# A change to a kernel

A Trainium2 kernel in Tile for eight cores. Each change is traced through the code before it is run; then its result is given, and at the end why.

## The reference

~~~python
import numpy as np
import jax
import jax.numpy as jnp
def _softmax(x, axis=-1):
    return jax.nn.softmax(x, axis=axis)
def _gelu(x):
    return jax.nn.gelu(x, approximate=True)
def _silu(x):
    return jax.nn.silu(x)
def _sigmoid(x):
    return jax.nn.sigmoid(x)
def _layernorm(x, axis=-1, eps=1e-05):
    m = jnp.mean(x, axis=axis, keepdims=True)
    v = jnp.var(x, axis=axis, keepdims=True)
    return (x - m) / jnp.sqrt(v + eps)
def _scatter_add(tgt, idx, src, axis=0):
    return tgt.at[idx].add(src)
def _segment_sum(src, seg, n):
    return jax.ops.segment_sum(src, seg, n)
kernel_name = 'mk_adj_resnorm_d2_adj_r2_8fed75'
def setup_float32(seed: int=0):
    np.random.seed(seed)
    _w = jnp.asarray
    def _rec_inputs():
        import jax
        import jax.numpy as jnp
        _gk = jax.random.key(0)
        x = -0.0005207 + 1.001 * jax.random.normal(jax.random.fold_in(_gk, 1), (8192, 128), jnp.float32)
        _a = jax.random.bernoulli(jax.random.fold_in(_gk, 2), 0.000976562, (8192, 8192))
        _a = jnp.logical_or(_a, jnp.eye(8192, dtype=bool))
        _af = _a.astype(jnp.float32)
        _af = _af * jax.random.uniform(jax.random.fold_in(_gk, 3), (8192, 8192), jnp.float32, 0.05, 1)
        adj = _af
        return (x, adj)
    x, adj = _rec_inputs()
    def _L0_gnn_setup():
        import jax, jax.numpy as jnp
        import numpy as np
        IN_DIM = 128
        OUT_DIM = 128
        N = 8192
        key = jax.random.key(0)
        k_x, k_adj, k_w, k_b = jax.random.split(key, 4)
        x = jax.random.normal(k_x, (N, IN_DIM), dtype=jnp.float32)
        adj = jax.random.uniform(k_adj, (N, N), dtype=jnp.float32)
        bound = 1.0 / np.sqrt(2 * IN_DIM)
        W = jax.random.uniform(k_w, (OUT_DIM, 2 * IN_DIM), dtype=jnp.float32, minval=-bound, maxval=bound)
        b = jax.random.uniform(k_b, (OUT_DIM,), dtype=jnp.float32, minval=-bound, maxval=bound)
        return {'x': x, 'adj': adj, 'W': W, 'b': b}
    _L0_gnn_all = _L0_gnn_setup()
    _L0_gnn_in = {k: v for k, v in _L0_gnn_all.items() if k in ('W', 'b')}
    del _L0_gnn_all
    def _L1_gnn_setup():
        import jax, jax.numpy as jnp
        import numpy as np
        ALPHA = 0.1
        N, F = (8192, 128)
        key = jax.random.key(0)
        k1, k2, k3 = jax.random.split(key, 3)
        x = jax.random.normal(k1, (N, F), dtype=jnp.float32)
        adj = jax.random.uniform(k2, (N, N), dtype=jnp.float32)
        h = jax.random.normal(k3, (N, F), dtype=jnp.float32)
        return {'x': x, 'adj': adj, 'h': h}
    _L1_gnn_all = _L1_gnn_setup()
    _L1_gnn_in = {k: v for k, v in _L1_gnn_all.items() if k in ('h',)}
    del _L1_gnn_all
    return {'x': x, 'adj': adj, 'L0_gnn_W': _L0_gnn_in['W'], 'L0_gnn_b': _L0_gnn_in['b'], 'L1_gnn_h': _L1_gnn_in['h']}
def reference_float32(x, adj, L0_gnn_W, L0_gnn_b, L1_gnn_h):
    import jax
    import jax.numpy as jnp
    def _L0_gnn_ref(x, adj, W, b):
        import jax, jax.numpy as jnp
        import numpy as np
        IN_DIM = 128
        OUT_DIM = 128
        N = 8192
        h_N = jnp.matmul(adj, x)
        h_cat = jnp.concatenate([x, h_N], axis=-1)
        out = jnp.maximum(jnp.einsum('nd,od->no', h_cat, W) + b, 0.0)
        return out
    def _L1_gnn_ref(x, adj, h):
        import jax, jax.numpy as jnp
        import numpy as np
        ALPHA = 0.1
        N, F = (8192, 128)
        return (1.0 - ALPHA) * (adj @ x) + ALPHA * h
    x = _layernorm(x + _L0_gnn_ref(x, adj, L0_gnn_W, L0_gnn_b), axis=-1)
    x = _layernorm(x + _L1_gnn_ref(x, adj, L1_gnn_h), axis=-1)
    return x
_drawn_inputs = setup_float32
def setup_float32(seed=0):
    import zlib
    import numpy as np
    out = dict(_drawn_inputs(seed))
    spreads = {}
    factors = {}
    for name, (base, spread) in spreads.items():
        noise = np.random.default_rng([zlib.crc32(name.encode()), seed]).standard_normal(out[name].shape)
        drawn = base * np.exp(spread * noise) if base else spread * noise
        out[name] = jnp.asarray(drawn.astype(out[name].dtype))
    for name, factor in factors.items():
        out[name] = (out[name] * factor).astype(out[name].dtype)
    return out
def setup_inputs():
    return {k: jnp.asarray(v).astype(jnp.bfloat16) for k, v in setup_float32(0).items()}
def reference(**inputs):
    out = reference_float32(**{k: v.astype(jnp.float32) for k, v in inputs.items()})
    return jax.tree.map(lambda v: v.astype(jnp.bfloat16), out)
~~~

## The kernel

This version passes the check below.

~~~python
from collections import deque
from concourse import bass, mybir
from concourse.masks import make_identity
FP = mybir.dt.float32
BF = mybir.dt.bfloat16
ALU = mybir.AluOpType
ACT = mybir.ActivationFunctionType
ENG = mybir.EngineType
GROUPS = [list(range(8))]
EPS = 1e-5
NQ = 8
FG = ((0, 1), (2, 3), (4, 5), (6,), (7,))
BANK = ((0, 0), (0, 1), (1, 0), (1, 1), (2, 0), (2, 1), (1, 2), (3, 0))
FGOF = {q: g for g, qs in enumerate(FG) for q in qs}
HN = 4
PREFETCH = 3
MM = 0.066
X1_WAIT, X1_LAST = 5.8, 3.8
def pace():
    t, ts = 4.0, []
    for n in range(4 * NQ):
        ts.append(t)
        t += 3.2 if n < 3 else 1.6
        if n > 8 and n % 4 == 0:
            t += 0.75
    return ts
def input_shard_spec():
    return {
        "adj": (("core_a", "core_b"), None),
        "L1_gnn_h": (("core_a", "core_b"), None),
    }
def kernel(tc, ins, outs):
    nc = tc.nc
    x, adj, W, b, h = (ins[k] for k in ("x", "adj", "L0_gnn_W", "L0_gnn_b", "L1_gnn_h"))
    out = outs[0]
    pid = nc.sync.partition_id()
    blk = pid // 2
    half = pid % 2
    apid = nc.scalar.partition_id()
    with (
        tc.sbuf_pool(name="const", bufs=1) as cpool,
        tc.sbuf_pool(name="wk", bufs=2) as wk,
        tc.psum_pool(name="pacc", bufs=1) as pacc,
        tc.manual_schedule(engines={ENG.PE, ENG.DVE, ENG.Activation, ENG.SP, ENG.Pool}),
    ):
        idb = cpool.tile([128, 128], BF, name="idb")
        make_identity(nc, idb[:])
        ones = cpool.tile([1, 128], BF, name="ones")
        nc.gpsimd.memset(ones[:], 1.0)
        mhalf = cpool.tile([128, 2], FP, name="mhalf")
        nc.gpsimd.memset(mhalf[:], -0.5)
        epst = cpool.tile([128, 1], FP, name="epst")
        nc.gpsimd.memset(epst[:], EPS)
        warm = cpool.tile([128, 1], FP, name="warm")
        nc.scalar.activation(warm[:], epst[:], ACT.Sqrt, bias=epst[:])
        wsb = cpool.tile([128, 256], BF, name="wsb")
        bsb = cpool.tile([1, 128], BF, name="bsb")
        xown = cpool.tile([128, 8, 128], BF, name="xown")
        wT = cpool.tile([128, 2, 128], BF, name="wT")
        xT = cpool.tile([128, 8, 128], BF, name="xT", tag="xT")
        adjT = [cpool.tile([128, 32, 128], FP, name=f"adjT{q}") for q in range(NQ)]
        x1all = [cpool.tile([128, 8, 128], BF, name=f"x1all{q}") for q in range(NQ)]
        x1t = cpool.tile([128, 8, 128], FP, name="x1t")
        adjv = adj[:, :].rearrange("(p b k) (a g m) -> b k a g p m", p=128, b=2, a=4, g=4)
        xv = x[:, :].rearrange("(a p k) d -> a p k d", a=4, k=16)
        hv = h[:, :].rearrange("(p b k) d -> b p k d", b=2, k=8)
        def ln_stats(y, n):
            st = wk.tile([128, n, 6], FP, name=f"st{n}")
            mv = wk.tile([128, n, 2], FP, name=f"mv{n}")
            for k in range(n):
                nc.vector.bn_stats(st[:, k, :], y[:, k, :])
            for k in range(n):
                nc.vector.bn_aggr(mv[:, k, :], st[:, k, :])
            return mv
        def ln_norm_pool(y, mv, dst, n):
            rs = wk.tile([128, n, 1], FP, name=f"rs{n}")
            nc.gpsimd.tensor_scalar(rs[:], mv[:, :, 1:2], EPS, None, ALU.add)
            nc.gpsimd.tensor_tensor(rs[:], rs[:], mhalf[:, 0:n].unsqueeze(2), ALU.pow)
            for k in range(n):
                nc.gpsimd.tensor_scalar(dst[:, k, :], y[:, k, :], mv[:, k, 0:1], rs[:, k, :], ALU.subtract, ALU.mult)
        def ln_norm(y, mv, dst, n):
            rs = wk.tile([128, n, 1], FP, name=f"rs{n}")
            nc.scalar.activation(rs[:], mv[:, :, 1:2], ACT.Sqrt, bias=epst[:])
            nc.vector.reciprocal(rs[:], rs[:])
            for k in range(n):
                nc.vector.tensor_scalar(dst[:, k, :], y[:, k, :], mv[:, k, 0:1], rs[:, k, :], ALU.subtract, ALU.mult)
        acc = [pacc.tile([128, 4, 128], FP, name=f"acc{i}") for i in range(4)]
        def blockT(q, a, kk):
            return adjT[q][:, a * 8 + kk // 2, :].bitcast(BF).rearrange("p (i e) -> p e i", e=2)[:, kk % 2, :]
        scr = acc[3][:, 3, :]
        wps = [pacc.tile([128, 4, 128], FP, name=f"wp{i}") for i in range(2)]
        todo = sorted(((rc, kc, a) for rc in range(NQ) for kc in range(NQ) for a in range(4)),
                      key=lambda u: (FGOF[u[0]], u[1], u[0], u[2]))
        started, laid, avail = set(), set(), {}
        clk = {"pe": 0.0}
        def l1_mm(rc, kc, a):
            bank, i = BANK[rc]
            for r in (2 * a, 2 * a + 1):
                nc.tensor.matmul(acc[bank][:, i, :], lhsT=blockT(rc, a, 8 * (r % 2) + kc),
                                 rhs=x1all[kc][:, r, :], start=bank not in started,
                                 stop=(kc == NQ - 1 and r == 7), skip_group_check=True)
                started.add(bank)
            clk["pe"] += 2 * MM
        def l1_until(t, most=1000):
            while clk["pe"] < t and most:
                most -= 1
                u = next((u for u in todo if (u[0], u[2]) in laid and clk["pe"] >= avail.get(u[1], 1e9)), None)
                if u is None:
                    nxt = min((v for v in avail.values() if v > clk["pe"]), default=t)
                    clk["pe"] = min(t, nxt)
                else:
                    todo.remove(u)
                    l1_mm(*u)
        st8 = {}
        def send(cc, i, dst, mine):
            inc = cc.remote_dma_broadcast_einops(dst, mine, remote_sem=cc.sems[i], repeat="R p f -> S p R f")
            cc.wait_inc(cc.sems[i], inc, acquire=[dst])
        def epi_a(q):
            y = wk.tile([128, 1, 128], FP, name="y1")
            nc.vector.scalar_tensor_tensor(y[:, 0, :], wps[q // 4][:, q % 4, :], 0.0, xown[:, q, :], ALU.max, ALU.add)
            st8["ln"] = (y, ln_stats(y, 1))
        def epi_b(q):
            x1 = wk.tile([128, 1, 128], BF, name="x1")
            (ln_norm if q == NQ - 1 else ln_norm_pool)(*st8["ln"], x1, 1)
            send(st8["cc"], q, x1all[q][:], x1[:, 0, :])
            if q < HN:
                nc.gpsimd.tensor_copy(x1t[:, q, :], x1[:, 0, :])
            else:
                nc.gpsimd.tensor_add(x1t[:, q, :], x1t[:, q, :], x1[:, 0, :])
        ov = out[:, :].rearrange("(a p b k) d -> b p a (k d)", a=4, b=2, k=8)
        ogs = [cpool.tile([128, 8, len(qs), 128], BF, name=f"og{g}") for g, qs in enumerate(FG)]
        with (
            tc.sbuf_pool(name="xp", bufs=1) as xpool,
            tc.sbuf_pool(name="nat", bufs=4) as npool,
            tc.collective(replica_groups=GROUPS, shared_outs=[t[:] for t in (*x1all, *ogs)], sems=NQ + len(FG)) as cc,
        ):
            st8["cc"] = cc
            nats = deque()
            def load_x(a):
                nc.sync.dma_start(out=xall[:, a].rearrange("p k d -> p (k d)"),
                                  in_=xv[a].rearrange("p k d -> p (k d)"))
            def load(n):
                if n >= 4 * NQ:
                    return
                q, a = n // 4, n % 4
                if n < 4:
                    load_x(n)
                nt = npool.tile([128, 4, 512], BF, name="nat")
                nc.sync.dma_start(
                    out=nt[:],
                    in_=adjv[bass.ds(half, 1), q, a].rearrange("b g (c v) m -> (b g) c v m", v=4))
                nats.append(nt)
                if n == 2:
                    nc.sync.dma_start(out=wsb[:], in_=W[:, :])
                    nc.sync.dma_start(out=bsb[:], in_=b[:].unsqueeze(0))
                if n == 16:
                    hsb = st8["hsb"] = cpool.tile([128, 8, 128], BF, name="hsb", tag="xT")
                    nc.sync.dma_start(out=hsb[:].rearrange("p k d -> p (k d)"),
                                      in_=hv[bass.ds(half, 1)].rearrange("b p k d -> p (b k d)"))
            xall = xpool.tile([128, 4, 16, 128], BF, name="xall")
            for n in range(PREFETCH):
                load(n)
            ts = pace()
            def dummy(k):
                for _ in range(k):
                    nc.tensor.matmul(scr, lhsT=idb[:], rhs=idb[:], start=True, stop=True)
            later = {}
            for n in range(4 * NQ):
                q, a = n // 4, n % 4
                if a == 0:
                    hps = pacc.tile([128, 128], FP, name="hps", tag="hps", bufs=2)
                load(n + PREFETCH)
                nt = nats.popleft()
                nc.vector.transpose(
                    adjT[q][:, a * 8:a * 8 + 8, :].rearrange("p s (t v) -> p v s t", v=4),
                    nt[:].bitcast(FP).rearrange("p v (t s) -> p v s t", s=8))
                l1_until(ts[n])
                if n == 3:
                    nc.scalar.copy(xown[:].rearrange("p k d -> p (k d)"),
                                   xall[:].rearrange("p a k d -> p (a k d)")[:, bass.ds(apid * 1024, 1024)])
                    for gg in range(2):
                        px = acc[gg][:].rearrange("p k d -> p (k d)").bitcast(BF).rearrange("p (k d) -> p k d", k=8)
                        for k in range(4):
                            nc.tensor.transpose(px[:, k, :], xown[:, gg * 4 + k, :], idb[:])
                        nc.scalar.copy(xT[:, gg * 4:(gg + 1) * 4, :], px[:, 0:4, :])
                if n == 2:
                    pw = acc[2][:].rearrange("p k d -> p (k d)").bitcast(BF).rearrange("p (k d) -> p k d", k=8)
                    for k in range(2):
                        nc.tensor.transpose(pw[:, k, :], wsb[:, k * 128:(k + 1) * 128], idb[:])
                    nc.scalar.copy(wT[:], pw[:, 0:2, :])
                if n < 5:
                    dummy(14 if n else 60)
                for kk in range(16):
                    nc.tensor.matmul(hps[:], lhsT=xall[:, a, kk, :], rhs=blockT(q, a, kk),
                                     start=(a == 0 and kk == 0), stop=(a == 3 and kk == 15))
                clk["pe"] = max(clk["pe"], ts[n]) + 16 * MM
                laid.add((q, a))
                if n == 18:
                    hsb = st8["hsb"]
                    nc.vector.scalar_tensor_tensor(x1t[:, 0:HN, :], hsb[:, 0:HN, :], 0.1, x1t[:, 0:HN, :],
                                                   ALU.mult, ALU.add)
                    nc.scalar.mul(x1t[:, HN:, :], hsb[:, HN:, :], 0.1)
                for act in later.pop(n, ()):
                    act()
                if n in (3, 4):
                    i = n - 3
                    for k in range(4):
                        o = wps[i][:, k, :]
                        nc.tensor.matmul(o, lhsT=ones[:], rhs=bsb[:], start=k == 0, stop=False, skip_group_check=True)
                    for k in range(4):
                        o = wps[i][:, k, :]
                        nc.tensor.matmul(o, lhsT=xT[:, 4 * i + k, :], rhs=wT[:, 0, :], start=False, stop=False,
                                         skip_group_check=True)
                if a == 3:
                    hT = wk.tile([128, 128], BF, name="hT")
                    nc.scalar.copy(hT[:], hps[:])
                    l1_until(clk["pe"] + 0.3)
                    nc.tensor.matmul(wps[q // 4][:, q % 4, :], lhsT=hT[:], rhs=wT[:, 1, :],
                                     start=False, stop=True, skip_group_check=True)
                    clk["pe"] += 0.1
                    avail[q] = clk["pe"] + (X1_WAIT if q < NQ - 1 else X1_LAST)
                    later[n + 1] = [lambda q=q: epi_a(q)]
                    later[n + 2] = [lambda q=q: epi_b(q)]
            for n in sorted(later):
                for act in later[n]:
                    act()
            l1_until(avail[NQ - 1])
            for g, qs in enumerate(FG):
                n, k0 = len(qs), qs[0]
                for u in [u for u in todo if u[0] in qs]:
                    l1_mm(*u)
                y = wk.tile([128, n, 128], FP, name=f"y{n}")
                nc.vector.scalar_tensor_tensor(y[:], acc[BANK[k0][0]][:, BANK[k0][1]:BANK[k0][1] + n, :], 0.9, x1t[:, k0:k0 + n, :],
                                               ALU.mult, ALU.add)
                mv = ln_stats(y, n)
                o = wk.tile([128, n, 128], BF, name=f"o{n}")
                ln_norm(y, mv, o, n)
                og = ogs[g]
                send(cc, NQ + g, og[:].rearrange("p r k d -> p r (k d)"), o[:].rearrange("p k d -> p (k d)"))
                for bb in range(2):
                    nc.sync.dma_start(out=ov[bb, :, :, k0 * 128:(k0 + n) * 128],
                                      in_=og[:].rearrange("p (a b) k d -> b p a (k d)", b=2)[bb])
~~~

## The check

Each version is built for the chip and then run in the instruction-level simulator with its race detector on. The run must end, and the outputs must be finite and agree with the reference within bounds. A version can fail by a data race, a semaphore race, a deadlock, NaN or inf, wrong values, a read of memory that it has not written, or a refusal by the build. The simulator fills memory that was never written with NaN and refuses most reads of bytes that still belong to an earlier tile. Tile gives a tile its slot at its first write; tiles of one tag take their slots in the order in which the code first writes them, while other ready work may be reordered; a deadlock over slots is found when the kernel is built.

## Change 1, to the kernel above

~~~diff
--- before.py
+++ after.py
@@ -15,14 +15,17 @@
 HN = 4
 PREFETCH = 3
 MM = 0.066
-X1_WAIT, X1_LAST = 5.8, 3.8
+X1_WAIT, X1_LAST = 6.6, 3.8
 def pace():
     t, ts = 4.0, []
     for n in range(4 * NQ):
+        if n:
+            t += 3.2 if n < 4 else 1.55
+            if n > 4 and n % 4 == 1:
+                t += 0.73
+            if n == 17:
+                t += 0.8
         ts.append(t)
-        t += 3.2 if n < 3 else 1.6
-        if n > 8 and n % 4 == 0:
-            t += 0.75
     return ts
 def input_shard_spec():
     return {
@@ -51,6 +54,8 @@
         nc.gpsimd.memset(mhalf[:], -0.5)
         epst = cpool.tile([128, 1], FP, name="epst")
         nc.gpsimd.memset(epst[:], EPS)
+        eps2 = cpool.tile([128, 1], FP, name="eps2")
+        nc.gpsimd.memset(eps2[:], EPS / 0.81)
         warm = cpool.tile([128, 1], FP, name="warm")
         nc.scalar.activation(warm[:], epst[:], ACT.Sqrt, bias=epst[:])
         wsb = cpool.tile([128, 256], BF, name="wsb")
@@ -78,9 +83,9 @@
             nc.gpsimd.tensor_tensor(rs[:], rs[:], mhalf[:, 0:n].unsqueeze(2), ALU.pow)
             for k in range(n):
                 nc.gpsimd.tensor_scalar(dst[:, k, :], y[:, k, :], mv[:, k, 0:1], rs[:, k, :], ALU.subtract, ALU.mult)
-        def ln_norm(y, mv, dst, n):
+        def ln_norm(y, mv, dst, n, eps=None):
             rs = wk.tile([128, n, 1], FP, name=f"rs{n}")
-            nc.scalar.activation(rs[:], mv[:, :, 1:2], ACT.Sqrt, bias=epst[:])
+            nc.scalar.activation(rs[:], mv[:, :, 1:2], ACT.Sqrt, bias=(eps or epst)[:])
             nc.vector.reciprocal(rs[:], rs[:])
             for k in range(n):
                 nc.vector.tensor_scalar(dst[:, k, :], y[:, k, :], mv[:, k, 0:1], rs[:, k, :], ALU.subtract, ALU.mult)
@@ -97,7 +102,7 @@
             bank, i = BANK[rc]
             for r in (2 * a, 2 * a + 1):
                 nc.tensor.matmul(acc[bank][:, i, :], lhsT=blockT(rc, a, 8 * (r % 2) + kc),
-                                 rhs=x1all[kc][:, r, :], start=bank not in started,
+                                 rhs=x1all[kc][:, r, :], start=bank not in started and rc != 7,
                                  stop=(kc == NQ - 1 and r == 7), skip_group_check=True)
                 started.add(bank)
             clk["pe"] += 2 * MM
@@ -128,7 +133,18 @@
             else:
                 nc.gpsimd.tensor_add(x1t[:, q, :], x1t[:, q, :], x1[:, 0, :])
         ov = out[:, :].rearrange("(a p b k) d -> b p a (k d)", a=4, b=2, k=8)
-        ogs = [cpool.tile([128, 8, len(qs), 128], BF, name=f"og{g}") for g, qs in enumerate(FG)]
+        ogs = [cpool.tile([128, 8, 2, 128], BF, name=f"og{g}") for g in range(4)]
+        def leave(g, o):
+            n, k0 = len(FG[g]), FG[g][0]
+            og = ogs[min(g, 3)]
+            i = k0 % 2
+            send(st8["cc"], NQ + g, og[:, :, i:i + n, :].rearrange("p r k d -> p r (k d)"),
+                 o[:].rearrange("p k d -> p (k d)"))
+            k0 -= i
+            for bb in range(2):
+                if i + n == 2:
+                    nc.sync.dma_start(out=ov[bb, :, :, k0 * 128:(k0 + 2) * 128],
+                                      in_=og[:].rearrange("p (a b) k d -> b p a (k d)", b=2)[bb])
         with (
             tc.sbuf_pool(name="xp", bufs=1) as xpool,
             tc.sbuf_pool(name="nat", bufs=4) as npool,
@@ -188,7 +204,7 @@
                     for k in range(2):
                         nc.tensor.transpose(pw[:, k, :], wsb[:, k * 128:(k + 1) * 128], idb[:])
                     nc.scalar.copy(wT[:], pw[:, 0:2, :])
-                if n < 5:
+                if n < 4:
                     dummy(14 if n else 60)
                 for kk in range(16):
                     nc.tensor.matmul(hps[:], lhsT=xall[:, a, kk, :], rhs=blockT(q, a, kk),
@@ -218,7 +234,7 @@
                     nc.tensor.matmul(wps[q // 4][:, q % 4, :], lhsT=hT[:], rhs=wT[:, 1, :],
                                      start=False, stop=True, skip_group_check=True)
                     clk["pe"] += 0.1
-                    avail[q] = clk["pe"] + (X1_WAIT if q < NQ - 1 else X1_LAST)
+                    avail[q] = clk["pe"] + (X1_WAIT - 1.2 * (q == 0) if q < NQ - 1 else X1_LAST)
                     later[n + 1] = [lambda q=q: epi_a(q)]
                     later[n + 2] = [lambda q=q: epi_b(q)]
             for n in sorted(later):
@@ -227,16 +243,21 @@
             l1_until(avail[NQ - 1])
             for g, qs in enumerate(FG):
                 n, k0 = len(qs), qs[0]
+                if g == len(FG) - 1:
+                    nc.vector.tensor_scalar(acc[3][:, 0, :], x1t[:, 7, :], 1 / 0.9, None, ALU.mult)
                 for u in [u for u in todo if u[0] in qs]:
                     l1_mm(*u)
+                if g == len(FG) - 1:
+                    y = acc[3][:, 0:1, :]
+                    mv = ln_stats(y, 1)
+                    o = wk.tile([128, 1, 128], BF, name="o1")
+                    ln_norm(y, mv, o, 1, eps2)
+                    leave(g, o)
+                    continue
                 y = wk.tile([128, n, 128], FP, name=f"y{n}")
                 nc.vector.scalar_tensor_tensor(y[:], acc[BANK[k0][0]][:, BANK[k0][1]:BANK[k0][1] + n, :], 0.9, x1t[:, k0:k0 + n, :],
                                                ALU.mult, ALU.add)
                 mv = ln_stats(y, n)
                 o = wk.tile([128, n, 128], BF, name=f"o{n}")
                 ln_norm(y, mv, o, n)
-                og = ogs[g]
-                send(cc, NQ + g, og[:].rearrange("p r k d -> p r (k d)"), o[:].rearrange("p k d -> p (k d)"))
-                for bb in range(2):
-                    nc.sync.dma_start(out=ov[bb, :, :, k0 * 128:(k0 + n) * 128],
-                                      in_=og[:].rearrange("p (a b) k d -> b p a (k d)", b=2)[bb])
+                leave(g, o)
~~~

### Trace

1. Hunks in order.
   - `X1_WAIT` becomes 6.6 and `pace()` is rewritten. These are build-time numbers that place matmuls in PE order.
   - `eps2` is a [128,1] fp32 constant holding EPS/0.81.
   - `ln_norm` gains `eps`.
   - `l1_mm`: `start` is now never true for rc 7 (bank `acc[3]`, slot 0).
   - `ogs`: four tiles [128,8,2,128] replace five. `leave` sends into a slice and stores once a pair is complete.
   - The dummies drop out at n = 4. They write `scr = acc[3][:, 3, :]`.
   - `avail[0]` takes 1.2 off the new `X1_WAIT`.
   - Tail: for g = 4, a VectorE write of x1t/0.9 goes into `acc[3][:, 0, :]`, then the matmuls run, then the statistics read PSUM directly.

2. Pacing. ts = 4.0, 7.2, 10.4, 13.6, then n=4: 15.15, n=5: 15.15+1.55+0.73 = 17.43, and n=17 gets a further 0.8. The last, n=31, is 15.15 + 27·1.55 + 7·0.73 + 0.8 = 62.91. Does a different order break a data dependency? `l1_until` only picks units whose `(rc, a)` is in `laid` and whose kc has an `avail`. `avail[q]` is set at n = 4q+3, while the send of `x1all[q]` is traced at n = 4q+5. Could a unit with kc=q be traced before that send? For q=0, hT is at n=3. `clk` is about 13.6+1.06+0.3+0.1 = 15.06, so avail[0] = 15.06+5.4 = 20.5. The send is traced in trip 5. `l1_until(ts[5])` goes only to 17.43 and `l1_until(ts[6])` to 18.98, both below 20.5. For n=7 the target is 20.53 and the send is already traced. This closes on the numbers.

3. A middle q, say q=3: hT at n=15. `clk` is at least ts[15]+1.4, and avail adds 6.6. `l1_until(ts[17])` reaches ts[15]+1.55+1.55+0.73+0.8 = ts[15]+4.63, which is below ts[15]+8. For q=7 the leftover `later` entries are flushed before `l1_until(avail[NQ - 1])`. Each kc is therefore sent before it is read.

4. `eps2` is written by `nc.gpsimd.memset(eps2[:], EPS / 0.81)` before any read. `(eps or epst)` picks `eps2` only for the last group. The algebra: with y' = y/0.9, var' = var/0.81, and eps scales the same way, so the normalised value is unchanged. It is correct provided PSUM holds A + x1t/0.9.

5. `ogs` sizes: before, 8·(2+2+2+1+1)·128 elements; now 8·8·128. The total is the same. Indices by g: g=0,1,2 have i=0, n=2 and store columns k0·128 to (k0+2)·128. g=3 has k0=6, i=0, n=1 and does not store. g=4 has k0=7, i=1, `og = ogs[3]`, and `k0 -= i` gives 6, so columns 768 to 1024 are stored. All columns are covered once.

6. Are both halves of `ogs[3]` landed before the store? Each `send` uses its own semaphore (`cc.sems[11]`, `cc.sems[12]`; 13 exist) and `wait_inc(..., acquire=[dst])` on its own half. The store reads the whole tile after both acquires and so depends on both. The halves are disjoint in bytes. No race appears.

7. Operand legality of the tail. `nc.vector.tensor_scalar(acc[3][:, 0, :], x1t[:, 7, :], ...)` writes fp32 to PSUM from SBUF, which is legal. `bn_stats` reads one PSUM input. The final subtract/multiply has one PSUM tensor and [P,1] scalars from SBUF. Tag `o1` is the one g=3 uses, with the same shape and two buffers. `x1t[:, 7, :]` was completed by `epi_b(7)`, flushed earlier.

8. PSUM engine order in bank 3: the PE dummies, the VectorE seed, the PE matmuls and the VectorE reads all touch one tile, so they are serialised. No collision.

9. Does the seed survive the first accumulating matmul? The bits of `acc[3]` columns 0..127 decide. Earlier PE writers of that bank are the dummies: `nc.tensor.matmul(scr, ..., start=True, stop=True)`, with `scr` in columns 384..511, for n = 0..3. The Trainium skill's PSUM page states that a `first_mm` matmul clears the bits of the whole 2 KiB bank over the quadrants it writes, and then sets them only on its own output columns. M is 128, so all four quadrants are covered. After the last dummy at n=3, columns 384..511 are set and columns 0..127 are clear.

10. Does anything set columns 0..127 before the seed? `px` uses `acc[0]` and `acc[1]`; `pw` uses `acc[2]`; `BANK` places only rc 7 in bank 3. The VectorE seed does not set them: the same page says VectorE writes leave the bits alone, and a matmul without `first_mm` overwrites engine-written data where the bit is clear. So if no rc 7 unit has run yet, the first one after the seed, with `start` False, overwrites x1t/0.9 on all 128×128 elements. The later ones add. PSUM ends as A alone.

11. The other case: could rc 7 units run earlier, from `l1_until` once (7,a) is laid? They sort last. PE slack from n=5 to the end is about 19 µs plus about 4, near 175 units of 0.132. Rows 0..6 with kc<7 already hold 7·7·4 = 196. Early rc 7 units are therefore unlikely, though a momentary shortage of available kc could admit some. In that case the bits would be set and the seed would survive, but the VectorE write would replace the partial sums already there. The terms of those kc blocks would be lost. Either branch gives a wrong sum.

12. Size: the lost term is x1 + 0.1h scaled by 1/0.9, with x1 layer-normalised, so about unit size per element. A is a sum of a handful of weighted unit terms. Normalising without the residual moves every element of row group 7 by a sizeable fraction of one. All values are finite, since columns 0..127 are written either way.

13. Bank 3 never sees `start` True from `l1_mm`; `skip_group_check=True` is passed, so the group check gives no reason for a refusal.

14. Ranking: the lost seed is met on every schedule. Sends, stores, pacing and operands closed. The forecast is finite but wrong outputs in the rows of block 7.

Verdict before the run: it gives wrong values (chance of passing: 7 in 100).

### Result

The version gave wrong values.

~~~text
AssertionError: relative error 1.667985e-01 > 2e-2
assert 0.16679853088386035 < 0.02
~~~

## Trying a fix

Steps 9 and 10 found it: rc 7 overwrites the seed, likely giving 1.667985e-01 against 2e-2. Columns 0 to 127 of `acc[3]` need set bits before the seed. Pointing `scr` at slot 0 makes the existing dummies set them and keeps the early seed.

~~~diff
--- before.py
+++ after.py
@@ -93,5 +93,5 @@
         def blockT(q, a, kk):
             return adjT[q][:, a * 8 + kk // 2, :].bitcast(BF).rearrange("p (i e) -> p e i", e=2)[:, kk % 2, :]
-        scr = acc[3][:, 3, :]
+        scr = acc[3][:, 0, :]
         wps = [pacc.tile([128, 4, 128], FP, name=f"wp{i}") for i in range(2)]
         todo = sorted(((rc, kc, a) for rc in range(NQ) for kc in range(NQ) for a in range(4)),
~~~

The dummies leave the bits of slot 0 set, the seed replaces their values, and every rc 7 matmul adds. The remaining risk is step 11's early rc 7 unit. Rows 0 to 6 offer 7·6·4 = 168 units with kc below 6 and 28 more with kc 6; PE slack holds about 160, so none should run before the tail. Nothing else writes bank 3 between dummies and seed. Chance of passing: 91 in 100.

The patched version passed the check.

The pass bears out the cause: with `scr` on slot 0 the existing dummies set the bits that the seed needs. The patch cures the fault, adds no instruction and gives up no part of the change. The forecast's "about 160" is an estimate, and the pass fits its view that no rc 7 unit ran before the tail. The patched version was not run on a chip.

## Why change 1 failed

The deciding rule is on the Trainium skill's PSUM page: VectorE and ScalarE writes leave the has_written bits alone, and a matmul without the first flag overwrites where the bit is clear. Before the change nothing rested on older bits: the first rc 7 matmul had `start` true, and x1t was added from SBUF after the sum.

On a chip. A chip would be harmed too: the page gives these bit rules as measured on trn2.

The trace in hindsight. The forecast was right, by the real cause; steps 9 and 10 decided it. Step 14 says "the lost seed is met on every schedule", while step 11 describes a branch where "the seed would survive". Step 11's "near 175 units of 0.132" was an estimate of slack, not a replay of `clk`. The patched version keeps the same `start` rule, and its seed still comes after the last `l1_until`, so its pass suggests that no rc 7 unit ran early and that the second branch of step 11 did not occur. The printed error agrees with step 12's finite, sizeable loss.

To carry over. When a VectorE or ScalarE write seeds a PSUM slice with values other than 0 for matmuls without the first flag, find the last TensorE write with that flag in the bank and check that the slice's has_written bits are set afterwards; also check that the seed does not replace a partial sum that is still needed.
